# A change to a kernel

A Trainium2 kernel in raw Bass. Each change is traced through the code before it is run; then its result is given, and at the end why.

## The inputs

From the reference program:

~~~python
kernel_name = 'mk_macaron_d4_jaxref_r8_22bfd1'
~~~

The reference program's inputs, by name, type and shape:

~~~text
L0_attn_x: float32 [4, 1024, 128]
L0_attn_qkv_w: float32 [128, 384]
L0_attn_qkv_b: float32 [384]
L0_attn_out_w: float32 [128, 128]
L0_attn_out_b: float32 [128]
L0_attn_g_attn: float32 [128]
L0_attn_b_attn: float32 [128]
L0_attn_g1: float32 [128]
L0_attn_b1: float32 [128]
L0_attn_g2: float32 [128]
L0_attn_b2: float32 [128]
L0_attn_w_ctx: float32 [128, 128]
L0_attn_w_x: float32 [128, 128]
L0_attn_b_inl: float32 [128]
L0_attn_ff_w1: float32 [128, 512]
L0_attn_ff_b1: float32 [512]
L0_attn_ff_w2: float32 [512, 128]
L0_attn_ff_b2: float32 [128]
L0_ffn_w_gate: float32 [352, 128]
L0_ffn_w_up: float32 [352, 128]
L0_ffn_w_down: float32 [128, 352]
L1_attn_W_qkv: float32 [128, 384]
L1_attn_b_qkv: float32 [384]
L1_attn_W_out: float32 [128, 128]
L1_attn_b_out: float32 [128]
L1_ffn_gate_w: float32 [8, 128]
L1_ffn_gate_up_proj: float32 [8, 1024, 128]
L1_ffn_down_proj: float32 [8, 128, 512]
L2_attn_W_qkv: float32 [128, 384]
L2_attn_W_out: float32 [128, 128]
L2_ffn_shared_w1: float32 [512, 128]
L2_ffn_shared_w2: float32 [128, 512]
L2_ffn_experts_w1: float32 [8, 512, 128]
L2_ffn_experts_w2: float32 [8, 128, 512]
L2_ffn_gate_w: float32 [8, 128]
L3_attn_Wq: float32 [128, 128]
L3_attn_Wk: float32 [128, 128]
L3_attn_Wv: float32 [128, 128]
L3_attn_Wo: float32 [128, 128]
L3_ffn_w1_w: float32 [512, 128]
L3_ffn_w1_s: float32 [512]
L3_ffn_w2_w: float32 [512, 128]
L3_ffn_w2_s: float32 [512]
L3_ffn_h1_w: float32 [512, 512]
L3_ffn_h1_s: float32 [512]
L3_ffn_h2_w: float32 [512, 512]
L3_ffn_h2_s: float32 [512]
L3_ffn_w3_w: float32 [128, 512]
L3_ffn_w3_s: float32 [128]
~~~

## The kernel

This version passes the check below. Parts that the changes do not touch are left out, as marked.

~~~python
from contextlib import ExitStack, contextmanager
import numpy as np
import concourse.bass as bass
from concourse import mybir
F32 = mybir.dt.float32
BF16 = mybir.dt.bfloat16
U32 = mybir.dt.uint32
F32R = mybir.dt.float32r
ALU = mybir.AluOpType
ACT = mybir.ActivationFunctionType
AX = mybir.AxisListType
P = 128
BATCH, SEQ = 4, 1024
TILES = BATCH * SEQ // P
CT = 4
CW = CT * P
CHUNKS = TILES // CT
HEADS, HD = 16, 8
EPS = 1e-5
NEG = -1.0e30
class Stage:
# ... lines 22 to 27 left out
    def sb(self, name, shape, dt=F32):
        return self.stack.enter_context(self.nc.sbuf_tensor(f"{self.name}_{name}", shape, dt))
    def ps(self, name, shape=(P, 512), dt=F32):
        return self.stack.enter_context(self.nc.psum_tensor(f"{self.name}_{name}", list(shape), dt))
    @contextmanager
    def block(self):
        with self.nc.Block() as block:
            yield block
            if self.prefetch:
                block.sync(self.prefetch)
        with self.nc.Block() as block:
            @block.sync
            def _(sp):
                for s in self.sems:
                    sp.sem_clear(s)
        self.stack.close()
class Chain:
    def __init__(self, eng, sem):
        self.eng, self.sem, self.at = eng, sem, 0
# ... lines 47 to 70 left out
class Front:
# ... lines 72 to 92 left out
    def power(self, p, c, u):
        p.wait_ge(self.s_mv, c + 1)
        p.tensor_tensor(self.ve[:, u, :], self.mv[:, u, :, 1], self.g.eps[:, 0:CT], ALU.add).then_inc(self.s_ve, 1)
# ... lines 96 to 117 left out
def moe_stage(nc, g, name, w_up, w_down, gate_w, n_exp, gated, shared, loaded, prefetch=None):
    st = Stage(nc, name, prefetch)
# ... lines 120 to 146 left out
        st.sem(n) for n in ("logits", "up", "silu", "h_ready", "down", "summed", "gate_chain", "weights"))
    s_whi, s_wlo, s_xhi, s_xlo = (st.sem(n) for n in ("w_hi", "w_lo", "x_hi", "x_lo"))
    GATE_OPS, DIFF_OPS = 17, 13
    with st.block() as block:
        @block.gpsimd
        def _(p):
            f.power(p, 0, 0)
            for e in range(NE):
                p.wait_ge(s_whi, e + 1)
                lower(p, w_lo[:, e, :], w_up[:, e, :], w_hi[:, e, :]).then_inc(s_wlo, 1)
            def body(c, u, last):
                if not last:
                    f.power(p, c + 1, 1 - u)
            over_chunks(p, body)
# ... lines 161 to 199 left out
        def _(a):
            a.sem_inc(f.s_copied, 1)
            if not gated:
                a.sem_inc(s_h, 2)
            f.copy(a, 0, 0)
            def body(c, u, last):
                for i in range(U):
                    a.wait_ge(s_up, c * U + i + 1)
                    if gated:
                        a.wait_ge(s_h, c * U + i + 1)
                        a.activation(s[:, i % 2, :], ps_g[i % 2][:], ACT.Silu).then_inc(s_silu, 1)
                    else:
                        a.wait_ge(s_down, c * U + i + 1)
                        a.activation(h[:, i % 2, :], ps_g[i % 2][:], ACT.Silu).then_inc(s_h, 1)
                    if i == 5:
                        a.wait_ge(s_gate, c * GATE_OPS + 1 + DIFF_OPS)
                        a.activation(w1[:], diff[:], ACT.Sigmoid)
                        a.activation(w2[:], diff[:], ACT.Sigmoid, scale=-1.0).then_inc(s_w, 1)
                    if i == U // 2 + 2 and not last:
                        f.copy(a, c + 1, 1 - u)
            over_chunks(a, body)
        @block.vector
        def _(v):
# ... lines 223 to 227 left out
            for sem, n in loaded:
# ... lines 229 to 240 left out
            def choose(c):
# ... lines 242 to 244 left out
                for row, top, one in ((logit, top1, one1), (t2, top2, one2)):
# ... lines 246 to 251 left out
                    if one is one1:
                        link.then(v.scalar_tensor_tensor(t2[:], one1[:], -3.0e38, logit[:], ALU.mult, ALU.add))
                link.then(v.tensor_tensor(diff[:], top1[:], top2[:], ALU.subtract))
            def weigh(c):
# ... lines 256 to 258 left out
                link.then(v.tensor_tensor(gates[:], one1[:], one2[:], ALU.add))
                link.then(v.tensor_scalar(gates[:], gates[:], 0.5, None, ALU.mult))
                assert link.at == GATE_OPS, link.at
            def add(c, u, e):
                v.wait_ge(s_down, c * U + FT * (e + 1) + 2)
                v.wait_ge(s_summed, c * NE + e + 2)
                for k in range(CT):
                    xt = flat(tile_of(g.x, c * CT + k))
                    gate = 0.5 if shared and e == n_exp - 1 else gates[:, k, e:e + 1]
                    last = v.scalar_tensor_tensor(xt, ps_d[(u * NE + e) % 2][:, k * P:(k + 1) * P], gate, xt, ALU.mult, ALU.add)
                last.then_inc(s_summed, 1)
            def body(c, u, last):
                choose(c)
                weighed = False
                for i, (e, j) in enumerate(units):
# ... lines 274 to 279 left out
                    if j == 2 and e >= 1:
                        add(c, u, e - 1)
# ... lines 282 to 287 left out
                add(c, u, n_exp - 1)
            over_chunks(v, body)
def ffn3_stage(nc, g, name, w, loaded):
    st = Stage(nc, name)
# ... lines 292 to 310 left out
    with st.block() as block:
        @block.gpsimd
        def _(p):
            f.power(p, 0, 0)
            for k, n in enumerate(names):
                p.wait_ge(s_whi, k + 1)
                lower(p, halves[n][1][:], w[n], halves[n][0][:]).then_inc(s_wlo, 1)
            def body(c, u, last):
                if not last:
                    f.power(p, c + 1, 1 - u)
            over_chunks(p, body)
# ... lines 322 to 359 left out
        def _(a):
            a.sem_inc(f.s_copied, 1)
            f.copy(a, 0, 0)
            def body(c, u, last):
                for j in range(FT):
                    a.wait_ge(s_up, c * FT + j + 1)
                    a.wait_ge(s_h[0], c * FT + max(j - 1, 0) + 1)
                    a.activation(s[:, j % 2, :], banks[2 * (j % 2)][:], ACT.Silu, scale=scale[:, j:j + 1]).then_inc(s_silu, 1)
                if not last:
                    f.copy(a, c + 1, 1 - u)
                for m in range(2):
                    for j in range(FT):
                        a.wait_ge(s_mid[m], c * FT + j + 1)
                        a.activation(h[m + 1][:, j, :], banks[j][:], ACT.Gelu,
                                     scale=scale[:, (m + 2) * FT + j:(m + 2) * FT + j + 1]).then_inc(s_h[m + 1], 1)
            over_chunks(a, body)
        @block.vector
        def _(v):
# ... lines 378 to 380 left out
            for sem, n in loaded:
# ... lines 382 to 396 left out
            def body(c, u, last):
# ... lines 398 to 415 left out
                v.scalar_tensor_tensor(xt, y[:], 0.5, xt, ALU.mult, ALU.add).then_inc(s_summed, 1)
# ... lines 417 to 435 left out
def linear_stage(nc, g, name, w, tables, q_scale, floor, loaded):
    st = Stage(nc, name)
    f = Front(st, g)
    rope = tables is not None
    wide = [P, CT, HEADS, HD]
# ... lines 441 to 446 left out
        st.ps(n) for n in ("ps_q", "ps_qs", "ps_k", "ps_ks", "ps_v", "ps_kv", "ps_out"))
    s_q, s_k, s_qe, s_ke, s_v, s_kv, s_num, s_out, s_vec, s_ones = (
        st.sem(n) for n in ("q_up", "k_up", "q_exp", "k_exp", "v_copied", "kv_added", "num", "out_up", "vec", "ones"))
    PER = 30 if rope else 18
    m = None
    def heads(ap):
        return ap.rearrange("p (t h d) -> p t h d", t=CT, d=HD)
    with st.block() as block:
        @block.vector
        def _(v):
# ... lines 457 to 461 left out
            def body(b, last):
                m.round(b)
                for u in range(2):
# ... lines 465 to 469 left out
                    if rope:
                        m.then(v.tensor_tensor(q1[:, u, :], ps_q[:], tables["cosT"][:, u * CW:(u + 1) * CW], ALU.mult))
                        m.then(v.tensor_tensor(q2[:, u, :], ps_qs[:], tables["sinT"][:, u * CW:(u + 1) * CW], ALU.mult))
                        m.mark(f"q{u}", v.tensor_tensor(q1[:, u, :], q1[:, u, :], q2[:, u, :], ALU.add))
# ... lines 474 to 477 left out
                    if rope:
                        cos, sin = (tables[n][:, u * CT:(u + 1) * CT, :].unsqueeze(2).to_broadcast(wide) for n in ("cos", "sin"))
                        m.then(v.tensor_tensor(heads(k1[:, u, :]), heads(ps_k[:]), cos, ALU.mult))
                        m.then(v.tensor_tensor(heads(k2[:, u, :]), heads(ps_ks[:]), sin, ALU.mult))
                        m.mark(f"k{u}", v.tensor_tensor(k1[:, u, :], k1[:, u, :], k2[:, u, :], ALU.add))
# ... lines 483 to 488 left out
                    m.mark(f"qf{u}", v.scalar_tensor_tensor(qf[:, u, :], qe[:, u, :], 1.0, q2[:, u, :], ALU.min, ALU.add))
                    v.wait_ge(s_ke, c + 1)
                    v.wait_ge(s_kv, c + 1)
                    m.mark(f"kf{u}", v.scalar_tensor_tensor(kf[:, u, :], ke[:, u, :], 1.0, k2[:, u, :], ALU.min, ALU.add))
# ... lines 493 to 500 left out
                for a in range(2):
                    v.wait_ge(s_out, b * 2 + a + 1)
                    xt = tile_of(g.x, (b * 2 + a) * CT, CT)
                    m.mark(f"x{a}", v.tensor_tensor(xt, ps_out[:].rearrange("p (t n) -> p t n", n=P), xt, ALU.add))
# ... lines 505 to 507 left out
        def _(p):
            f.power(p, 0, 0)
            def body(c, u, last):
                if not last:
                    f.power(p, c + 1, 1 - u)
            over_chunks(p, body)
        @block.tensor
        def _(pe):
# ... lines 516 to 518 left out
            for sem, n in loaded:
# ... lines 520 to 561 left out
        def _(a):
            a.sem_inc(f.s_copied, 1)
            a.sem_inc(s_v, 1)
            f.copy(a, 0, 0)
            a.wait_ge(s_ones, 1)
            def body(b, last):
                for u in range(2):
                    c = b * 2 + u
                    m.wait(a, b, f"q{u}")
                    a.activation(qe[:, u, :], (q1[:, u, :] if rope else ps_q[:]), ACT.Exp, scale=q_scale).then_inc(s_qe, 1)
                    a.wait_ge(s_k, c + 1)
                    a.wait_ge(s_kv, c + 2)
                    a.activation(v1[:, :, 0:P], ps_v[:].rearrange("p (t n) -> p t n", n=P), ACT.Copy).then_inc(s_v, 1)
                    m.wait(a, b, f"k{u}")
                    a.activation(ke[:, u, :], (k1[:, u, :] if rope else ps_k[:]), ACT.Exp).then_inc(s_ke, 1)
                    if not (last and u):
                        f.copy(a, c + 1, 1 - u)
            over_batches(a, body)
# ... lines 580 to 584 left out
class Fp4:
# ... lines 586 to 613 left out
    def round(self, v, r, rows=P, nb=None):
# ... lines 615 to 620 left out
        m.then(v.scalar_tensor_tensor(a, a, BELOW, b, ALU.mult, ALU.add))
# ... lines 622 to 636 left out
def ffn0_weights(nc, g, d, w_up, w_down):
    st = Stage(nc, "fp4w")
# ... lines 639 to 648 left out
    with st.block() as block:
        @block.sync
        def _(sp):
            for i, (src, rows, nb) in enumerate(jobs):
                sp.dma_start(raw[i][0:rows, :], src).then_inc(s_raw, 16)
        @block.vector
        def _(v):
            fp4.on(v)
            v.wait_ge(s_raw, 16 * len(jobs))
            for i, (_, rows, nb) in enumerate(jobs):
                fp4.scales(v, fp4.cut(raw[i], rows), i, rows, nb)
                fp4.round(v, i, rows, nb)
        @block.gpsimd
        def _(p):
            for i, (_, rows, nb) in enumerate(jobs):
                fp4.divide(p, fp4.cut(raw[i], rows), i, rows, nb)
                fp4.back(p, fp4.cut(q[i], rows), i, rows, nb)
        @block.tensor
        def _(pe):
            for i in range(6):
                rows = jobs[i][1]
                fp4.wait_done(pe, i)
                if i >= 2:
                    pe.wait_ge(s_copied, i - 1)
                pe.transpose(bank[i % 2][:, 0:rows], q[i][0:rows, :], g.ident[0:rows, 0:rows]).then_inc(s_turned, 1)
            fp4.wait_done(pe, 6)
            for k, (at, rows) in enumerate(FFN0_CUTS):
                pe.wait_ge(s_copied, 5 + k)
                pe.transpose(bank[k % 2][0:rows, 0:P], q[6][:, at:at + rows], g.ident[:]).then_inc(s_turned, 1)
        @block.scalar
        def _(a):
            for i in range(6):
                rows = jobs[i][1]
                at = (i // 3) * FFN0 + FFN0_CUTS[i % 3][0]
                a.wait_ge(s_turned, i + 1)
                a.copy(w_up[:, at:at + rows], bank[i % 2][:, 0:rows]).then_inc(s_copied, 1)
            for k, (at, rows) in enumerate(FFN0_CUTS):
                a.wait_ge(s_turned, 7 + k)
                a.copy(w_down[0:rows, k, :], bank[k % 2][0:rows, 0:P]).then_inc(s_copied, 1)
def ffn0_stage(nc, g, name, w_up, w_down, prefetch=None):
    st = Stage(nc, name, prefetch)
# ... lines 690 to 702 left out
        st.sem(n) for n in ("up", "silu", "h", "h_turned", "h_copied", "down_tile", "down", "summed", "zeroed"))
# ... lines 704 to 707 left out
    with st.block() as block:
        @block.vector
        def _(v):
# ... lines 711 to 735 left out
            def body(c, u, last):
# ... lines 737 to 750 left out
                v.scalar_tensor_tensor(xt, ps_d[:].rearrange("p (t n) -> p t n", n=P), 0.5, xt, ALU.mult, ALU.add).then_inc(s_sum, 1)
# ... lines 752 to 818 left out
        def _(a):
            a.sem_inc(f.s_copied, 1)
            a.sem_inc(s_hc, 1)
            def silu(c):
                for t in range(CT):
                    a.wait_ge(s_up, c * CT + t + 1)
                    a.wait_ge(s_h, c * CT + t + 1)
                    a.activation(s[:, t % 2, :], ps_g[t % 2][:, 0:FFN0], ACT.Silu).then_inc(s_silu, 1)
            f.copy(a, 0, 0)
            silu(0)
            f.copy(a, 1, 1)
            def body(c, u, last):
                if left(c) >= 1:
                    silu(c + 1)
                for t in range(CT):
                    a.wait_ge(s_ht, c * CT + t + 3)
                    a.copy(hT[:, t % 2, :], ps_h[:, 0:3 * P]).then_inc(s_hc, 1)
                if left(c) >= 2:
                    f.copy(a, c + 2, u)
            over_chunks(a, body)
class Steps:
    def __init__(self, sem, names):
        self.sem, self.names, self.per = sem, names, len(names)
# ... lines 842 to 853 left out
class Norm:
# ... lines 855 to 871 left out
    def power(self, p, r):
        p.wait_ge(self.s_mv, r + 1)
        p.tensor_tensor(self.ve[:], self.mv[:, :, 1], self.g.eps[:, 0:CT], ALU.add).then_inc(self.s_ve, 1)
# ... lines 875 to 881 left out
def qkv_stage(nc, g, name, w, affine, q_parts, k_parts, values, loaded):
    st = Stage(nc, name)
# ... lines 884 to 888 left out
    parts = st.sb("parts", [P, 2, 2, 3, CW], BF16)
# ... lines 890 to 894 left out
    with st.block() as block:
        @block.sync
        def _(sp):
            for s in s_stored:
                sp.sem_inc(s, 32)
            def body(c, u, last):
                for side, dst in enumerate((q_parts, k_parts)):
                    sp.wait_ge(s_third[side], c + 1)
                    sp.wait_ge(s_second[side], c + 1)
                    sp.dma_start(dst[:, :, bass.ds(c * CW, CW)].rearrange("j p t -> p j t"), parts[:, u, side]).then_inc(s_stored[u], 16)
            over_chunks(sp, body)
            for s in s_stored:
                sp.wait_ge(s, 32 + 16 * CHUNKS)
        @block.gpsimd
        def _(p):
            def power(c, u):
                f.power(p, c, u)
                if affine:
                    again.power(p, c)
            power(0, 0)
            def body(c, u, last):
                if not last:
                    power(c + 1, 1 - u)
            over_chunks(p, body)
# ... lines 919 to 928 left out
        def _(v):
            v.sem_inc(s_vout, 1)
            for s in s_rest:
                v.sem_inc(s, 1)
            v.memset(values, 1.0).then_inc(s_ones, 1)
            v.wait_ge(s_ones, 1)
            normed(v, 0, 0)
            def body(c, u, last):
                if not last:
                    normed(v, c + 1, 1 - u)
                for side in range(2):
                    v.wait_ge(s_first[side], c + 2)
                    v.tensor_tensor(rest[:, u, side, :], full[:, side, :], parts[:, u, side, 0, :], ALU.subtract).then_inc(s_rest[side], 1)
                v.wait_ge(s_vup, c + 1)
                v.tensor_tensor(values[:, bass.ds(c * CT, CT), :, 0:HD], ps_v[:].rearrange("p (t h d) -> p t h d", t=CT, d=HD),
                                w["bv"].rearrange("p (h d) -> p h d", d=HD).unsqueeze(1).to_broadcast([P, CT, HEADS, HD]),
                                ALU.add).then_inc(s_vout, 1)
                for side in range(2):
                    v.wait_ge(s_second[side], c + 1)
                    v.tensor_tensor(parts[:, u, side, 2, :], rest[:, u, side, :], parts[:, u, side, 1, :], ALU.subtract).then_inc(s_third[side], 1)
            over_chunks(v, body)
        @block.tensor
        def _(pe):
            pe.sem_inc(f.s_turned, 2)
            f.turn(pe, 0, 0, xn2)
            for sem, n in loaded:
                pe.wait_ge(sem, n)
            def body(c, u, last):
                f.ready(pe, c)
                for side, n in enumerate("qk"):
                    pe.wait_ge(s_first[side], c + 1)
                    pe.matmul(bank[side][:], w[n], f.xT[:, u, :], start=True, stop=True).then_inc(s_up[side], 1)
                pe.wait_ge(s_vout, c + 1)
                for t in range(CT):
                    mm = pe.matmul(ps_v[:, t * P:(t + 1) * P], f.xT[:, u, t * P:(t + 1) * P], w["v"],
                                   start=(t == 0), stop=(t == CT - 1), skip_group_check=True)
                mm.then_inc(s_vup, 1)
                if not last:
                    f.turn(pe, c + 1, 1 - u, xn2)
            over_chunks(pe, body)
        @block.scalar
        def _(a):
            a.sem_inc(f.s_copied, 1)
# ... lines 972 to 977 stand in the diff
                for side, b in enumerate(("bq", "bk")):
                    a.wait_ge(s_up[side], c + 1)
                    a.wait_ge(s_rest[side], c + 1)
                    a.activation(full[:, side, :], bank[side][:], ACT.Identity, bias=w[b])
                    a.activation(parts[:, u, side, 0, :], bank[side][:], ACT.Identity, bias=w[b]).then_inc(s_first[side], 1)
                if not last:
                    a.wait_ge(s_vup, c + 1)
                    f.copy(a, c + 1, 1 - u, gain, bias)
                for side in range(2):
                    a.wait_ge(s_rest[side], c + 2)
                    a.activation(parts[:, u, side, 1, :], rest[:, u, side, :], ACT.Copy).then_inc(s_second[side], 1)
            over_chunks(a, body)
PAIRS = [(0, 0), (0, 1), (1, 0), (1, 1), (0, 2), (2, 0)]
QK_ROWS = HD * len(PAIRS)
GH = 4
GROUPS = HEADS // GH
TPB = SEQ // P
def core_stage(nc, g, name, causal, q_parts, k_parts, m_dram, k_sb, values, att):
    st = Stage(nc, name)
    ROWS = QK_ROWS + 3
    NG = BATCH * GROUPS
    q_sb = st.sb("q_sb", [P, GROUPS, GH, SEQ], BF16)
    pr = st.sb("pr", [P, 2, 2, 2, CW])
    vals = st.sb("vals", [P, 2, TPB, GH, 32])
    oT = st.sb("oT", [P, 2, CW])
    mx = st.sb("mx", [P, GH * TPB, 2])
    mrow = st.sb("mrow", [P, GH * TPB])
    left = st.sb("left", [GH * TPB, P])
    nm = st.sb("nm", [GH * TPB, 3, P], BF16)
    rec = st.sb("rec", [P, CT, GH])
    one = [st.ps(f"one{i}") for i in range(2)]
    two = [st.ps(f"two{i}", (P, 2, CW)) for i in range(2)]
    ps_o, ps_x = st.ps("ps_o"), st.ps("ps_x")
    tiles = []
    for h in range(GH):
        for qt in range(TPB):
            keys = (qt + 1) * P if causal else SEQ
            for kc in range(-(-keys // CW)):
                width = min(CW, keys - kc * CW)
                tiles.append((h, qt, kc, width, width - P if causal and (kc + 1) * CW >= keys else None))
    steps = []
    for c in range(2):
# ... lines 1020 to 1025 left out
    def plan(firsts, second, more):
# ... lines 1027 to 1041 left out
        for k in range(1, N2 + 1):
# ... lines 1043 to 1051 left out
            else:
                slot()
                if moved is not None:
# ... lines 1055 to 1074 left out
        st.sem(n) for n in ("first", "first_read", "row", "neg", "m_stored", "m_loaded", "second", "exp", "weighed", "moved",
                            "turned", "normed", "recip", "vals", "zero", "ones", "low"))
    s_loaded = [st.sem(f"loaded{i}") for i in range(GROUPS)]
# ... lines 1078 to 1080 left out
    with st.block() as block:
        @block.sync
        def _(sp):
            sp.sem_inc(s_mst, 16)
            sp.wait_ge(s_ones, 1)
            sp.wait_ge(s_zero, 1)
            def load(b, hq):
                sp.wait_ge(s_second, (b * GROUPS + hq + 1) * 2 * N2)
                for side, (dst, src) in enumerate(((q_sb, q_parts), (k_sb, k_parts))):
                    for r, pair in enumerate(PAIRS):
                        rows = src[pair[side], hq * GH * HD:(hq + 1) * GH * HD, bass.ds(b * SEQ, SEQ)]
                        sp.dma_start(dst[r * HD:(r + 1) * HD, hq], rows.rearrange("(h d) t -> d h t", d=HD)).then_inc(s_loaded[hq], 16)
                sp.dma_start(q_sb[QK_ROWS:ROWS, hq], q_sb[ROWS:ROWS + 3, hq]).then_inc(s_loaded[hq], 16)
            def maxima(b, hq):
                n = b * GROUPS + hq
                sp.wait_ge(s_neg, (n + 1) * 3)
                sp.dma_start(m_dram[bass.ds(n, 1)].rearrange("o j (r q) -> r (o j) q", q=P), nm[:]).then_inc(s_mst, 16)
                sp.wait_ge(s_mst, (n + 2) * 16)
                sp.dma_start(q_sb[QK_ROWS:ROWS, hq].rearrange("j h t -> j (h t)"),
                             m_dram[bass.ds(n, 1)].rearrange("o j n -> (o j) n")).then_inc(s_mld, 16)
            load(0, 0)
            load(0, 1)
            load(0, 2)
            maxima(0, 0)
            with sp.Fori(0, BATCH - 1) as b:
                for hq in range(GROUPS):
                    load(*after(b, hq, 3))
                    maxima(*after(b, hq, 1))
            for hq in range(GROUPS):
                if hq < GROUPS - 3:
                    load(BATCH - 1, hq + 3)
# ... lines 1112 to 1114 left out
        def _(p):
            p.memset(q_sb[:], 0.0).then_inc(s_zero, 1)
            p.memset(vals[:], 0.0).then_inc(s_zero, 1)
            p.wait_ge(s_zero, 2)
            def copy(b, hq):
                p.wait_ge(s_weighed, (b * GROUPS + hq + 1) * N2)
                p.tensor_copy(vals[:, hq % 2, :, :, 0:HD + 1],
                              values[:, bass.ds(b * TPB, TPB), hq * GH:(hq + 1) * GH, :]).then_inc(s_vals, 1)
            with p.Fori(0, BATCH) as b:
                for hq in range(GROUPS):
                    copy(b, hq)
        @block.tensor
        def _(pe):
# ... lines 1128 to 1130 left out
            def emit(what, k, b, hq):
                n = b * GROUPS + hq
                if what == "first":
# ... lines 1134 to 1137 left out
                    mm = pe.matmul(one[k % 2][:, 0:width], q_sb[:, hq, h, qt * P:(qt + 1) * P],
                                   k_sb[:, hq, h, kc * CW:kc * CW + width], start=True, stop=mask is None)
                    if mask is not None:
# ... lines 1141 to 1146 left out
                elif what in ("second0", "second1"):
# ... lines 1148 to 1152 left out
                    for i in range(2):
                        h = hp * 2 + i
                        mm = pe.matmul(two[hp][:, i, off:CW], k_sb[:, hq, h, j * P:(j + 1) * P],
# ... lines 1156 to 1178 left out
        def _(a):
            a.sem_inc(s_exp, 2)
            a.sem_inc(s_moved, 1)
            def emit(what, k, b, hq):
                n = b * GROUPS + hq
                if what in ("second0", "second1"):
                    off, hp = steps[k][2], int(what[-1])
                    a.wait_ge(s_second, 8 * N2 + (n * N2 + k) * 2 + hp + 1)
                    a.wait_ge(s_weighed, n * N2 + k - 1 + 2 * N2)
                    a.activation(pr[:, k % 2, hp, :, off:CW], two[hp][:, :, off:CW], ACT.Exp, scale=HD ** -0.5).then_inc(s_exp, 1)
                elif what == "move":
                    a.wait_ge(s_weighed, 2 * N2 + n * N2 + ends[k] + 1)
                    a.wait_ge(s_turned, 2 * n + k + 1)
                    a.copy(oT[:, k, :], ps_o[:]).then_inc(s_moved, 1)
            over_groups(a, emit)
        @block.vector
        def _(v):
            v.sem_inc(s_read, 2)
            v.sem_inc(s_normed, 1)
            v.memset(k_sb, 1.0).then_inc(s_ones, 1)
            v.memset(mx[:], -3.0e38).then_inc(s_low, 1)
            v.wait_ge(s_low, 1)
            def emit(what, k, b, hq):
# ... lines 1202 to 1221 left out
                elif what == "out":
                    v.wait_ge(s_turned, 2 * n + k + 3)
                    heads = ps_x[:].rearrange("p (t h m) -> p t h m", t=CT, m=32)
                    v.reciprocal(rec[:], heads[:, :, :, HD]).then_inc(s_rec, 1)
                    v.wait_ge(s_rec, 2 * n + k + 1)
                    v.tensor_tensor(att[:, bass.ds(b * TPB + k * CT, CT), hq * GH * HD:(hq + 1) * GH * HD].rearrange("p t (h d) -> p t h d", d=HD),
                                    heads[:, :, :, 0:HD], rec[:].unsqueeze(3).to_broadcast([P, CT, GH, HD]), ALU.mult).then_inc(s_normed, 1)
            over_groups(v, emit)
def project_stage(nc, g, name, att, w_out, b_out, prefetch=None):
    st = Stage(nc, name, prefetch)
# ... lines 1232 to 1237 left out
    with st.block() as block:
        @block.gpsimd
        def _(p):
            def body(c, u, last):
                p.wait_ge(s_turned, c + 1)
                p.tensor_copy(taken[:, u], tile_of(att, c * CT, CT)).then_inc(s_taken, 1)
            over_chunks(p, body)
        @block.tensor
        def _(pe):
            pe.sem_inc(s_turned, 2)
            def turn(c, u):
                pe.wait_ge(s_taken, c + 1)
                pe.wait_ge(s_copied, c + 1)
                for t in range(CT):
                    mm = pe.transpose(ps_t[u][:, t * P:(t + 1) * P], taken[:, u, t, :], g.ident[:])
                mm.then_inc(s_turned, 1)
            turn(0, 0)
            def body(c, u, last):
                if not last:
                    turn(c + 1, 1 - u)
                pe.wait_ge(s_copied, c + 3)
                pe.wait_ge(s_summed, c + 1)
                for t in range(CT):
                    mm = pe.matmul(ps_o[u][:, t * P:(t + 1) * P], aT[:, u, t * P:(t + 1) * P], w_out,
                                   start=(t == 0), stop=(t == CT - 1), skip_group_check=True)
                mm.then_inc(s_up, 1)
            over_chunks(pe, body)
        @block.scalar
        def _(a):
            a.sem_inc(s_copied, 2)
            a.sem_inc(s_up, 2)
            def body(c, u, last):
                a.wait_ge(s_turned, c + 3)
                a.wait_ge(s_up, c + 1)
                a.copy(aT[:, u, :], ps_t[u][:]).then_inc(s_copied, 1)
            over_chunks(a, body)
        @block.vector
        def _(v):
            v.sem_inc(s_summed, 2)
            def body(c, u, last):
                v.wait_ge(s_up, c + 3)
                v.tensor_tensor(y[:, u], ps_o[u][:].rearrange("p (t n) -> p t n", n=P), b_out.unsqueeze(1).to_broadcast([P, CT, P]),
                                ALU.add).then_inc(s_y, 1)
                v.wait_ge(s_y, c + 1)
                xt = tile_of(g.x, c * CT, CT)
                v.tensor_tensor(xt, y[:, u], xt, ALU.add).then_inc(s_summed, 1)
            over_chunks(v, body)
def finish0_stage(nc, g, name, att, w):
    ITERS, DT, FT = 8, 0.1, 4
    st = Stage(nc, name)
# ... lines 1288 to 1318 left out
    with st.block() as block:
        @block.gpsimd
        def _(p):
            def body(b, last):
                pe_s.round()
                for a in two:
                    pe_s.wait_before(p, b, f"turn_att{a}")
                    p.tensor_copy(taken[:, a], tile_of(att, (b * 2 + a) * CT, CT)).then_inc(s_taken, 1)
                for n in (n0, n1, n2):
                    for a in two:
                        n.power(p, b * 2 + a)
            over_batches(p, body)
# ... lines 1331 to 1411 left out
                    act_s.done(f"hT{a}", s.activation(hT[:, a, :], C[a][:], ACT.Identity, bias=w["b2"], scale=w["g2"]))
                for k, (a, j) in enumerate(ff):
                    pe_s.wait(s, b, f"f1_{a}{j}")
                    act_s.done(f"gelu{a}{j}", s.activation(h4[:, a, j, :], D[k % 2][:], ACT.Gelu, bias=w["ff_b1"][:, j:j + 1]))
            over_batches(s, body)
        @block.vector
        def _(v):
            vec_s.start(v)
            def own(b, name, ins):
                vec_s.done(name, ins)
                vec_s.wait(v, b, name)
            def body(b, last):
                vec_s.round()
                xt = [[flat(tile_of(g.x, (b * 2 + a) * CT + k)) for k in range(CT)] for a in two]
                for a in two:
                    n0.statistics(v, xt[a], b * 2 + a)
                    own(b, f"z{a}", n0.apply(v, xt[a], tiles(z, a), b * 2 + a))
                for a in two:
                    pe_s.wait(v, b, f"c{a}")
                    own(b, f"z2a{a}", v.tensor_tensor(z[:, a], cut(B[a][:]), z[:, a], ALU.add))
                    own(b, f"z2b{a}", v.tensor_tensor(z[:, a], z[:, a], w["b_out"].unsqueeze(1).to_broadcast([P, CT, P]), ALU.add))
                    n1.statistics(v, tiles(z, a), b * 2 + a)
                    vec_s.done(f"zn{a}", n1.apply(v, tiles(z, a), tiles(zn, a), b * 2 + a))
                for i, a in scan:
                    act_s.wait(v, b, f"u{i}{a}")
                    if i == 0:
                        own(b, f"d{i}{a}", v.tensor_tensor(vT[:, a, :], uT[:, a, :], sT[:, a, :], ALU.subtract))
                    else:
                        own(b, f"d{i}{a}", v.tensor_tensor(hT[:, a, :], uT[:, a, :], sT[:, a, :], ALU.subtract))
                        own(b, f"v{i}{a}", v.scalar_tensor_tensor(vT[:, a, :], vT[:, a, :], 1.0 - DT, hT[:, a, :], ALU.mult, ALU.add))
                    vec_s.done(f"s{i}{a}", v.scalar_tensor_tensor(sT[:, a, :], vT[:, a, :], DT * DT, sT[:, a, :], ALU.mult, ALU.add))
                    vec_s.wait(v, b, f"s{i}{a}")
                for a in two:
                    pe_s.wait(v, b, f"turn_s{a}")
                    own(b, f"z3{a}", v.tensor_tensor(z[:, a], cut(A[a][:]), z[:, a], ALU.add))
                    n2.statistics(v, tiles(z, a), b * 2 + a)
                    own(b, f"hn{a}", n2.apply(v, tiles(z, a), tiles(zn, a), b * 2 + a))
                    own(b, f"b{a}", v.tensor_tensor(z[:, a], z[:, a], w["ff_b2"].unsqueeze(1).to_broadcast([P, CT, P]), ALU.add))
                for a in two:
                    pe_s.wait(v, b, f"f2_{a}{FT - 1}")
                    own(b, f"y{a}", v.tensor_tensor(z[:, a], cut(B[a][:]), z[:, a], ALU.add))
                    xc = tile_of(g.x, (b * 2 + a) * CT, CT)
                    own(b, f"x{a}", v.tensor_tensor(xc, z[:, a], xc, ALU.add))
# ... lines 1455 to 1461 stand in the diff
            return stack.enter_context(nc.sbuf_tensor(name, shape, dt))
        def sem(name):
            return stack.enter_context(nc.semaphore(name))
        g.x = sb("x", [P, TILES, P])
        g.ident = sb("ident", [P, P])
        g.mhalf = sb("minus_half", [P, 8])
        g.eps = sb("eps", [P, 8])
        g.blocks = sb("blocks", [P, P])
        g.identb = sb("ident_bf16", [P, P], BF16)
        g.mask_f = sb("mask_f32", [P, 2, P])
        g.mask = sb("mask", [P, 2, P], BF16)
        g.mask_q, g.mask_k = g.mask[:, 0, :], g.mask[:, 1, :]
        g.falling = sb("falling", [P, CT * 8])
        g.ar1 = sb("arena1", [P, 12800])
        until_layer3 = stack.enter_context(ExitStack())
        g.ar2 = until_layer3.enter_context(nc.sbuf_tensor("arena2", [P, 9224], F32))
        loaded = {}
        def loads(sp, layer, pairs):
            s = loaded[layer][0]
            for dst, src in pairs:
                sp.dma_start(dst, src).then_inc(s, 16)
            loaded[layer][1] += 16 * len(pairs)
        for layer in ("a0", "l1", "l2", "a2", "l3"):
            loaded[layer] = [sem(f"loaded_{layer}"), 0]
        s_first = sem("loaded_first")
        w1_up = g.ar1[:, 0:8192].rearrange("p (e n) -> p e n", e=8)
        w1_down = g.ar1[:, 8192:12288].rearrange("p (e j n) -> p e j n", e=8, j=4)
        w1_gate = g.ar1[:, 12288:12296]
        pairs1 = [(g.ar1[:, 0:8192], d["m1_up"]), (g.ar1[:, 8192:12288], d["m1_down"]), (w1_gate, d["m1_gate"])]
        w2_up = g.ar2[:, 0:4608].rearrange("p (e n) -> p e n", e=9)
        w2_down = g.ar2[:, 4608:9216].rearrange("p (e j n) -> p e j n", e=9, j=4)
        w2_gate = g.ar2[:, 9216:9224]
        pairs2 = [(g.ar2[:, 0:4608], d["m2_up"]), (g.ar2[:, 4608:9216], d["m2_down"]), (w2_gate, d["m2_gate"])]
        o3 = {}
        at = 6400
        pairs3 = []
        for n in ("f3_w1", "f3_w2", "f3_h1", "f3_h2", "f3_w3", "f3_scale", "a3_qkv", "a3_out"):
            w = d[n].shape[1]
            o3[n] = g.ar1[:, at:at + w]
            pairs3.append((o3[n], d[n]))
            at += w
        assert at + P <= 12800
        o3["f3_s3"] = g.ar1[:, at:at + P]
        pairs3.append((o3["f3_s3"], d["f3_s3"].to_broadcast([P, P])))
        a2 = g.ar1[:, 6400:6400 + 6 * P]
        rope_T = g.ar1[:, 7168:7168 + 2 * SEQ]
        rope_t = g.ar1[:, 9216:9216 + 2 * SEQ // P * HD].rearrange("p (k t d) -> p k t d", k=2, d=HD)
        pairs_a2 = [(a2, d["a2"]), (rope_T, d["rope_T"]), (rope_t, d["rope_t"])]
        w_a2 = {n: a2[:, k * P:(k + 1) * P] for k, n in enumerate(("q", "qs", "k", "ks", "v", "out"))}
        tables = {"cosT": rope_T[:, 0:SEQ], "sinT": rope_T[:, SEQ:2 * SEQ], "cos": rope_t[:, 0], "sin": rope_t[:, 1]}
        w_a3 = {n: o3["a3_qkv"][:, k * P:(k + 1) * P] for k, n in enumerate("qkv")} | {"out": o3["a3_out"]}
        w0_up = g.ar2[:, 0:2 * FFN0]
        w0_down = g.ar2[:, 2 * FFN0:2 * FFN0 + 3 * P].rearrange("p (k n) -> p k n", k=3)
        at0 = 2 * FFN0 + 3 * P
        a0 = g.ar2[:, at0:at0 + 1792]
        col0 = g.ar2[:, at0 + 1792:at0 + 1808]
        row0 = g.ar2[:, at0 + 1808:at0 + 1808 + 3 * P].rearrange("p (k n) -> p k n", k=3)
        at_att = at0 + 1808 + 3 * P
        att = g.ar2[:, at_att:at_att + TILES * P].rearrange("p (t n) -> p t n", n=P)
        at1 = at_att + TILES * P
        a1 = g.ar2[:, at1:at1 + 4 * P]
        col1 = g.ar2[:, at1 + 4 * P:at1 + 4 * P + 2]
        row1 = g.ar2[:, at1 + 4 * P + 2:at1 + 6 * P + 2].rearrange("p (k n) -> p k n", k=2)
        assert at1 + 6 * P + 2 <= 9224
        pairs0 = [(a0, d["a0"]), (col0, d["a0_col"]), (row0, d["a0_row"].to_broadcast([P, 3, P])),
                  (a1, d["a1"]), (col1, d["a1_col"]), (row1, d["a1_row"].to_broadcast([P, 2, P]))]
        cut0 = {n: a0[:, k * P:(k + 1) * P] for k, n in enumerate(("q", "k", "v", "out", "ctx", "x"))}
        col = {n: col0[:, k:k + 1] for k, n in enumerate(("bq", "bk", "b_out_col", "g_attn", "b_attn", "g1", "b1", "g2", "b2", "b_inl"))}
        w_a0 = cut0 | col | {"bv": row0[:, 0], "b_out": row0[:, 1], "ff_b2": row0[:, 2], "ff1": a0[:, 6 * P:10 * P],
                             "ff2": a0[:, 10 * P:14 * P].rearrange("p (k n) -> p k n", k=4), "ff_b1": col0[:, 10:14]}
        w_a1 = {n: a1[:, k * P:(k + 1) * P] for k, n in enumerate(("q", "k", "v", "out"))}
        w_a1 |= {"bq": col1[:, 0:1], "bk": col1[:, 1:2], "bv": row1[:, 0], "b_out": row1[:, 1]}
        k_sb = g.ar1[:, 0:8192].bitcast(BF16).rearrange("p (g h t) -> p g h t", g=GROUPS, h=GH)
        values = g.ar1[:, 8192:12800].rearrange("p (t h m) -> p t h m", t=TILES, h=HEADS)
        q_parts, k_parts = (nc.dram_tensor(n, (3, P, TILES * P), BF16).ap() for n in ("q_parts", "k_parts"))
        m_dram = nc.dram_tensor("maxima", (BATCH * GROUPS, 3, GH * SEQ), BF16).ap()
        st = Stage(nc, "start")
        s_set = st.sem("set")
        with st.block() as block:
            @block.sync
            def _(sp):
                sp.dma_start(g.ident[:], d["ident"]).then_inc(s_first, 16)
                sp.dma_start(g.falling[:], d["falling"].to_broadcast([P, CT * 8])).then_inc(s_first, 16)
                sp.dma_start(g.x[:], d["x"].rearrange("b (n p) d -> p (b n) d", p=P)).then_inc(s_first, 16)
                sp.dma_start(g.blocks[:], d["blocks"]).then_inc(s_first, 16)
                sp.dma_start(g.mask_f[:], d["mask"]).then_inc(s_first, 16)
                sp.wait_ge(s_first, 80)
            @block.vector
            def _(v):
                v.memset(g.mhalf[:], -0.5).then_inc(s_set, 1)
                v.memset(g.eps[:], EPS).then_inc(s_set, 1)
                v.wait_ge(s_first, 80)
                v.tensor_copy(g.identb[:], g.ident[:]).then_inc(s_set, 1)
# ... lines 1555 to 1600 stand in the diff
            @block.sync
            def _(sp):
                sp.dma_start(out.rearrange("b (n p) d -> p (b n) d", p=P), g.x[:]).then_inc(s_out, 16)
                sp.wait_ge(s_out, 16)
def layout(i):
    c = np.ascontiguousarray
    d = {"x": i["L0_attn_x"]}
    d["ident"] = np.eye(P, dtype=np.float32)
    d["falling"] = np.tile(np.arange(8, 0, -1, dtype=np.float32), CT)[None]
    d["m1_up"] = i["L1_ffn_gate_up_proj"].transpose(2, 0, 1).reshape(P, -1)
    d["m1_down"] = i["L1_ffn_down_proj"].reshape(8, P, 4, P).transpose(3, 0, 2, 1).reshape(P, -1)
    d["m1_gate"] = i["L1_ffn_gate_w"].T
    up2 = np.concatenate([i["L2_ffn_experts_w1"], i["L2_ffn_shared_w1"][None]])
    down2 = np.concatenate([i["L2_ffn_experts_w2"], i["L2_ffn_shared_w2"][None]])
    d["m2_up"] = up2.transpose(2, 0, 1).reshape(P, -1)
    d["m2_down"] = down2.reshape(9, P, 4, P).transpose(3, 0, 2, 1).reshape(P, -1)
    d["m2_gate"] = i["L2_ffn_gate_w"].T
    def tiled(w):
        return w.reshape(-1, P, w.shape[1]).transpose(1, 0, 2).reshape(P, -1)
    d["f3_w1"], d["f3_w2"] = i["L3_ffn_w1_w"].T, i["L3_ffn_w2_w"].T
    d["f3_h1"], d["f3_h2"], d["f3_w3"] = (tiled(i[f"L3_ffn_{n}_w"].T) for n in ("h1", "h2", "w3"))
    d["f3_scale"] = np.concatenate([i[f"L3_ffn_{n}_s"].reshape(4, P).T for n in ("w1", "w2", "h1", "h2")], axis=1)
    d["f3_s3"] = i["L3_ffn_w3_s"][None]
    d["a3_qkv"] = np.concatenate([i[f"L3_attn_W{n}"].T for n in "qkv"], axis=1)
    d["a3_out"] = i["L3_attn_Wo"].T
    def swapped(w):
        return w.reshape(P, HEADS, 2, HD // 2)[:, :, ::-1].reshape(P, P)
    q, k, v = np.split(i["L2_attn_W_qkv"], 3, axis=1)
    d["a2"] = np.concatenate([q, swapped(q), k, swapped(k), v, i["L2_attn_W_out"]], axis=1)
    freq = np.float32(1) / np.float32(500000.0) ** (np.arange(0, HD, 2, dtype=np.float32) / np.float32(HD))
    angle = np.arange(SEQ, dtype=np.float32)[:, None] * np.concatenate([freq, freq])[None]
    sign = np.repeat(np.array([-1, 1], np.float32), HD // 2)
    cos, sin = np.cos(angle).astype(np.float32), np.sin(angle).astype(np.float32) * sign
    d["rope_T"] = np.concatenate([np.tile(cos.T, (HEADS, 1)), np.tile(sin.T, (HEADS, 1))], axis=1)
    d["rope_t"] = np.stack([t.reshape(SEQ // P, P, HD).transpose(1, 0, 2) for t in (cos, sin)], axis=1)
    d["blocks"] = np.kron(np.eye(HEADS, dtype=np.float32), np.ones((HD, HD), np.float32))
    d["f0_gate"], d["f0_up"], d["f0_down"] = (i[f"L0_ffn_w_{n}"] for n in ("gate", "up", "down"))
    behind = np.where(np.arange(P)[None] > np.arange(P)[:, None], np.float32(NEG), np.float32(0))
    d["mask"] = np.stack([behind, behind.T], axis=1)
    a = {n: i[f"L0_attn_{n}"] for n in ("qkv_w", "qkv_b", "out_w", "out_b", "g_attn", "b_attn", "g1", "b1", "g2", "b2", "w_ctx", "w_x",
                                        "b_inl", "ff_w1", "ff_b1", "ff_w2", "ff_b2")}
    bq, bk, bv = np.split(a["qkv_b"], 3)
    d["a0"] = np.concatenate([a["qkv_w"], a["out_w"], a["w_ctx"], a["w_x"], a["ff_w1"], tiled(a["ff_w2"])], axis=1)
    d["a0_col"] = np.stack([bq, bk, a["out_b"], a["g_attn"], a["b_attn"], a["g1"], a["b1"], a["g2"], a["b2"], a["b_inl"],
                            *a["ff_b1"].reshape(4, P), bq, bk], axis=1)
    d["a0_row"] = np.stack([bv, a["out_b"], a["ff_b2"]])[None]
    qkv = i["L1_attn_W_qkv"].reshape(P, HEADS, 3, HD).transpose(0, 2, 1, 3).reshape(P, 3 * P)
    bq, bk, bv = i["L1_attn_b_qkv"].reshape(HEADS, 3, HD).transpose(1, 0, 2).reshape(3, P)
# ... lines 1649 to 1652 left out
def kernel(**inputs):
# ... lines 1654 to 1659 left out
    build(nc, d, out)
    r = run_bass_kernel_spmd(nc, [arrays], core_ids=[0])
    return r.results[0]["out_0"]
~~~

## The check

Each version is built for the chip and then run in the instruction-level simulator with its race detector on. The run must end, and the outputs must be finite and agree with the reference within bounds. A version can fail by a data race, a semaphore race, a deadlock, NaN or inf, wrong values, a read of memory that it has not written, or a refusal by the build. The simulator fills memory that was never written with NaN and refuses most reads of bytes that still belong to an earlier tile.

## Change 1, to the kernel above

~~~diff
--- before.py
+++ after.py
@@ -972,6 +972,8 @@
             for s in s_first:
                 a.sem_inc(s, 1)
             gain, bias = affine or (1.0, 0.0)
+            for sem, n in loaded:
+                a.wait_ge(sem, n)
             f.copy(a, 0, 0, gain, bias)
             def body(c, u, last):
                 a.wait_ge(s_stored[u], (c - u) * 16 + 32)
@@ -1455,7 +1457,7 @@
             over_batches(v, body)
 class Globals:
     pass
-def build(nc, d, out, parts=None):
+def build(nc, d, out):
     g = Globals()
     with ExitStack() as stack:
         def sb(name, shape, dt=F32):
@@ -1555,46 +1557,24 @@
                 v.tensor_copy(g.mask[:], g.mask_f[:]).then_inc(s_set, 1)
         def later(layer, pairs):
             return lambda sp: loads(sp, layer, pairs)
-        def load_now(layer, pairs):
-            st = Stage(nc, "load" + layer)
-            with st.block() as block:
-                @block.sync
-                def _(sp):
-                    loads(sp, layer, pairs)
-                    sp.wait_ge(loaded[layer][0], loaded[layer][1])
-        todo = range(12) if parts is None else parts
-        for part in todo:
-            if part in (1, 4) and not loaded["a0"][1]:
-                load_now("a0", pairs0)
-            if part == 1:
-                qkv_stage(nc, g, "qkv0", w_a0, (w_a0["g_attn"], w_a0["b_attn"]), q_parts, k_parts, values, [loaded["a0"]])
-                core_stage(nc, g, "core0", True, q_parts, k_parts, m_dram, k_sb, values, att)
-                finish0_stage(nc, g, "finish0", att, w_a0)
-            if part == 4:
-                qkv_stage(nc, g, "qkv1", w_a1, None, q_parts, k_parts, values, [loaded["a0"]])
-                core_stage(nc, g, "core1", False, q_parts, k_parts, m_dram, k_sb, values, att)
-                project_stage(nc, g, "project1", att, w_a1["out"], w_a1["b_out"])
-            if part in (3, 5):
-                load_now("l1", pairs1)
-                moe_stage(nc, g, f"moe1_{part}", w1_up, w1_down, w1_gate, 8, True, False, [loaded["l1"]])
-            if part in (6, 8) and not loaded['l2'][1]:
-                load_now("l2", pairs2)
-            if part in (6, 8):
-                moe_stage(nc, g, f"moe2_{part}", w2_up, w2_down, w2_gate, 9, False, True, [loaded["l2"]])
-            if part == 7:
-                load_now("a2", pairs_a2)
-                linear_stage(nc, g, "attn2", w_a2, tables, HD ** -0.5, (ALU.max, 1e-6), [loaded["a2"]])
-            if part in (9, 10, 11) and not loaded["l3"][1]:
-                until_layer3.close()
-                load_now("l3", pairs3)
-            if part in (9, 11):
-                ffn3_stage(nc, g, f"ffn3_{part}", o3, [loaded["l3"]])
-            if part == 10:
-                linear_stage(nc, g, "attn3", w_a3, None, 1.0, (ALU.add, 1e-6), [loaded["l3"]])
-            if part in (0, 2):
-                if part == todo[0]:
-                    ffn0_weights(nc, g, d, w0_up, w0_down)
-                ffn0_stage(nc, g, f"ffn0_{part}", w0_up, w0_down)
+        ffn0_weights(nc, g, d, w0_up, w0_down)
+        ffn0_stage(nc, g, "ffn0_first", w0_up, w0_down, later("a0", pairs0))
+        qkv_stage(nc, g, "qkv0", w_a0, (w_a0["g_attn"], w_a0["b_attn"]), q_parts, k_parts, values, [loaded["a0"]])
+        core_stage(nc, g, "core0", True, q_parts, k_parts, m_dram, k_sb, values, att)
+        finish0_stage(nc, g, "finish0", att, w_a0)
+        ffn0_stage(nc, g, "ffn0_second", w0_up, w0_down, later("l1", pairs1))
+        moe_stage(nc, g, "moe1_first", w1_up, w1_down, w1_gate, 8, True, False, [loaded["l1"]])
+        qkv_stage(nc, g, "qkv1", w_a1, None, q_parts, k_parts, values, [loaded["a0"]])
+        core_stage(nc, g, "core1", False, q_parts, k_parts, m_dram, k_sb, values, att)
+        project_stage(nc, g, "project1", att, w_a1["out"], w_a1["b_out"], later("l1", pairs1))
+        moe_stage(nc, g, "moe1_second", w1_up, w1_down, w1_gate, 8, True, False, [loaded["l1"]], later("l2", pairs2))
+        moe_stage(nc, g, "moe2_first", w2_up, w2_down, w2_gate, 9, False, True, [loaded["l2"]], later("a2", pairs_a2))
+        linear_stage(nc, g, "attn2", w_a2, tables, HD ** -0.5, (ALU.max, 1e-6), [loaded["a2"]])
+        moe_stage(nc, g, "moe2_second", w2_up, w2_down, w2_gate, 9, False, True, [loaded["l2"]], later("l3", pairs3))
+        until_layer3.close()
+        ffn3_stage(nc, g, "ffn3_first", o3, [loaded["l3"]])
+        linear_stage(nc, g, "attn3", w_a3, None, 1.0, (ALU.add, 1e-6), [loaded["l3"]])
+        ffn3_stage(nc, g, "ffn3_second", o3, [loaded["l3"]])
         st = Stage(nc, "end")
         s_out = st.sem("stored")
         with st.block() as block:
~~~

### Trace

1. The hunks in order.
 - `qkv_stage`, scalar block: `for sem, n in loaded: a.wait_ge(sem, n)` is added before `f.copy(a, 0, 0, gain, bias)`. Semaphore `loaded_a0`.
 - `build` loses `parts=None`.
 - `load_now` and the loop over parts go. A straight list of stages comes in, with prefetches `later("a0", pairs0)`, `later("l1", pairs1)` twice, `later("l2", pairs2)`, `later("a2", pairs_a2)` and `later("l3", pairs3)`. Buffers are `arena1` and `arena2`; semaphores are the five `loaded_*`.

2. Signature and names. `kernel` calls `build(nc, d, out)`, three arguments, so the dropped parameter is not missed. `later` is kept and returns a lambda over `sp`. `ffn0_stage`, `moe_stage` and `project_stage` all take `prefetch=None` last. In `moe_stage` the prefetch follows `loaded`, as the new calls place it. The stage order matches parts 0 to 11. Stage names are distinct. Closed.

3. Mechanism. `block` yields, then `block.sync(self.prefetch)` adds the loads on the sync queue inside the stage's own block. Nothing in `loads` waits, so those DMAs may run beside the whole stage and beyond it. The removed `sp.wait_ge(loaded[layer][0], loaded[layer][1])` finished each load before the consumer stage. Two obligations follow: the destination must be dead from the start of the prefetching stage, and the first reader must wait.

4. Semaphore values. `pairs0` has six entries, so `loaded_a0` ends at 96. `pairs1` has three: 48 after the second ffn0, 96 after `project1`. `pairs2` gives 48, `pairs_a2` 48, and `pairs3` has eight plus `f3_s3`, so 144. `loaded[layer]` is a mutable list, and the prefetch is handed over before the stage's block closes, hence before the consumer is built. `moe1_first` therefore waits for 48 and `moe1_second` for 96. Could the second batch help meet the first wait? It is issued in `project1`, after the block of `moe1_first` has ended. The Trainium skill's DMA page warns that only the full count says all data landed; each wait here is the full total of every DMA issued so far. `sem_clear` walks `self.sems` only, and the `loaded_*` semaphores come from `build`'s own `sem`. No semaphore race.

5. `ffn0_first` with a0. Destination: `arena2` from `at0 = 2 * FFN0 + 3 * P` for `a0`, `col0`, `row0`, then `a1`, `col1`, `row1` past `att`. The stage reads `w0_up` at 0 to 2·FFN0 and `w0_down` just below `at0`. The ranges are disjoint.

6. `qkv0` readers of a0. Suspicion: which engine reads `w_a0` before the load lands? PE: `f.turn(pe, 0, 0, xn2)` uses no weight, then `for sem, n in loaded: pe.wait_ge(sem, n)` precedes the matmuls. Scalar: `f.copy(a, 0, 0, gain, bias)` reads `g_attn` and `b_attn` before anything from a weight matmul, so without a wait it would race the DMA. The added loop stands in front of it; the later `bias=w[b]` is covered too. Vector: `w["bv"]` is read after `v.wait_ge(s_vup, c + 1)`, which at c = 0 needs the PE's first increment, made after the PE's wait. Could the new wait deadlock? The loads were issued in the previous stage and depend on nothing. PE's first turn needs nothing that scalar does behind the new wait. GpSimd uses `g.eps` and `g.mhalf`, no loaded weight. Closed by the added lines.

7. `core0` and `finish0`. `att` lies between `row0` and `a1`. `finish0` reads `w_a0` after the block of `qkv0`, where 96 was already awaited. Nothing is in flight.

8. `ffn0_second` with l1, into `arena1` 0 to 12296. The occupants were `k_sb` (0 to 8192) and `values` (8192 to 12800), last used in `core0`; `finish0` takes `att` and `w_a0` from `arena2`. `w0` columns in `arena2` were not overwritten by a0, att or a1. Clear.

9. `moe1_first`. GpSimd reads `w_up[:, e, :]` only after `p.wait_ge(s_whi, e + 1)`. The scalar block reads no weight. The vector block contains the `loaded` loop. The tensor block, in lines 161 to 199, is left out; its first reads of `gate_w` and `w_down` cannot be traced. Those waits used to be redundant under `load_now` and now carry the order, so this is the residual risk. Nothing printed shows a missing one.

10. `qkv1`, `core1`, `project1`. `w_a1` sits in `arena2` past `att`; neither l1 nor moe1 touches it. `qkv1` overwrites `values` in `arena1` after moe1 is done, and `core1` overwrites `k_sb`. `affine` is None there, and the added scalar wait on 96 is already met. `project1` prefetches l1 again into `arena1`: it reads `att` and `w_a1`, both `arena2`. `core1` has ended, so `k_sb` and `values` are dead. Clear.

11. `moe1_second` with l2: `pairs2` covers `arena2` 0 to 9224, which wipes w0, a0, att and a1. Does anything later read them? `project1` was the last user of `att`, `w_a1["out"]` and `b_out`, and no ffn0 or qkv stage follows. moe1 weights are in `arena1`. Clear.

12. `moe2_first` with a2: `arena1` 6400 to 7168, 7168 to 9216, and 9216 + 2·8·8 = 9344. `moe2_first` reads `arena2`; moe1 is over. Clear.

13. `attn2`. The `for sem, n in loaded` line is in the tensor block. Vector reads `cosT` in the same instruction as `ps_q[:]`, and `cos` with `ps_k[:]`, which PE produces from the loaded weights. The waits on `s_q` and `s_k` in lines 465 to 477 are left out. The data flow itself demands them, and through them the table loads are ordered as well, since PE waits for all 48.

14. `moe2_second` with l3: `arena1` from 6400 up, over a2's bytes. `attn2` finished in the stage before. l2 weights remain intact in `arena2`, and `loaded["l2"]` is still 48.

15. `until_layer3.close()` comes after `moe2_second`. The l3 loads possibly still in flight write `arena1`, not the freed `arena2`, so ffn3's new tensors cannot meet them.

16. `ffn3_first`. Vector has the `loaded` loop; GpSimd's `lower` follows `s_whi`. Scalar's `scale=scale[:, j:j + 1]` follows `a.wait_ge(s_up, ...)`, an increment from the up matmuls, which use the halves made from the loaded weights. PE lines are left out. `attn3` then finds 144 already met.

17. Weighing. Every prefetch destination is dead for the whole stage that issues it, all counts are full totals, and no new tensor is allocated. The riskiest new access is the scalar engine's read of `g_attn` and `b_attn` in `qkv0`, closed by the added wait before `f.copy(a, 0, 0, gain, bias)`. If a fault exists, it is a data race on a moe or ffn3 tensor read in the unseen lines. The forecast is that the version passes.

Verdict before the run: it passes the check (chance of passing: 81 in 100).

### Result

The version passed the check.

## Why change 1 passed

A near version failed with a data race:

~~~text
RaceCondition: Single-core race (core 0)
READ(arena2) without proper synchronization with prior op WRITE(arena2) that updates loaded_a0 to 32, but this READ only waited on loaded_a0 >= 0. The prior op is SDMA packets on HWDGE queue of SP (qSPDynamicHW) engines 0,1,2,3,4,5,6,7,8,9,10,11,12,13,14,15 (#13 on engine 0).
Prior Instruction I-1274 :  SP DMACopy out=[dt.float32@arena2_set+2880:[[9224, 128], [1, 16]]] in=[dt.float32@in_a0_col_set:[[16, 128], [1, 16]]] queue=qSPDynamicHW mode=Copy oob_is_err=True cce_op=AluOpType.bypass single_packet=False ant_dge_precooked=True  update:S[loaded_a0]+=16
[cut]
~~~

From that version to this one:

~~~diff
--- before.py
+++ after.py
@@ -973,4 +973,6 @@
                 a.sem_inc(s, 1)
             gain, bias = affine or (1.0, 0.0)
+            for sem, n in loaded:
+                a.wait_ge(sem, n)
             f.copy(a, 0, 0, gain, bias)
             def body(c, u, last):
~~~

The easiest place to break was the scalar engine's first use of layer 0's attention constants. Before the change, `load_now("a0", pairs0)` ended with `sp.wait_ge(loaded[layer][0], loaded[layer][1])` in a block of its own, so every byte had landed before `qkv0`. The change issues those six DMAs on the sync queue inside the block of `ffn0_first`, and `loads` waits for none of them. In `qkv0`, `f.copy(a, 0, 0, gain, bias)` takes `g_attn` and `b_attn` from `col0`; it follows only the transposes, which use no loaded weight. The added `for sem, n in loaded: a.wait_ge(sem, n)` waits for 6 × 16 = 96 on `loaded_a0`.

The near version lacks just those two lines. Its message names a READ of `arena2` that waited on `loaded_a0 >= 0`, against the DMA from `in_a0_col_set` that brings the count to 32: the second of `pairs0`, `(col0, d["a0_col"])`. The reading instruction is not printed; it is likely the scalar copy with `gain` and `bias`. The rule comes from the message and from the code: a reader of these loads needs a wait that proves the load complete, its own or through a chain. The Trainium skill's DMA page adds that only the full count means that all data landed.

On a chip. No chip run of this version is shown, and a pass in the simulator leaves that open.

The trace in hindsight. The forecast was right. Step 6 decided it: it singled out `g_attn` and `b_attn` as the reads that no matmul orders, and the near version's message confirms a race on the `a0_col` load. Recounted: 96, 48, 96 and 144 hold for the semaphores, 9344 for the end of the tables, 9224 for `arena2`. Steps 9, 13 and 16 rested partly on left-out lines (the tensor blocks, and in step 13 the waits on `s_q` and `s_k`); the pass settles those doubts for the simulator.

To carry over. When a blocking weight load becomes a prefetch with no wait, list each engine that reads the loaded bytes and find its own wait or a chain from one; per-partition scale and bias operands used before the first weight matmul get no order from the tensor engine's wait when that wait stands behind the transposes, as here.
